# A change to a kernel

A Trainium2 kernel in raw Bass. Each change is traced through the code before it is run; then its result is given, and at the end why.

## The inputs

From the reference program:

~~~python
kernel_name = 'mk_conv_preact_d2_conv_nhwc128_r4_1607e8'
~~~

The reference program's inputs, by name, type and shape:

~~~text
x: float32 [1, 96, 96, 32]
L0_conv_mask: float32 [1, 96, 96]
L0_conv_ln_gamma: float32 [32]
L0_conv_ln_beta: float32 [32]
L0_conv_w_bias: float32 [4, 32]
L0_conv_wq: float32 [4, 32, 32]
L0_conv_wk: float32 [4, 32, 32]
L0_conv_wv: float32 [4, 32, 32]
L0_conv_wg: float32 [4, 32, 32]
L0_conv_bg: float32 [4, 32]
L0_conv_wo: float32 [32, 128]
L0_conv_bo: float32 [32]
L1_conv_mask: float32 [1, 96, 96]
L1_conv_ln_in_w: float32 [32]
L1_conv_ln_in_b: float32 [32]
L1_conv_a_g_w: float32 [32, 32]
L1_conv_a_g_b: float32 [32]
L1_conv_a_p_w: float32 [32, 32]
L1_conv_a_p_b: float32 [32]
L1_conv_b_g_w: float32 [32, 32]
L1_conv_b_g_b: float32 [32]
L1_conv_b_p_w: float32 [32, 32]
L1_conv_b_p_b: float32 [32]
L1_conv_g_w: float32 [32, 32]
L1_conv_g_b: float32 [32]
L1_conv_ln_out_w: float32 [32]
L1_conv_ln_out_b: float32 [32]
L1_conv_z_w: float32 [32, 32]
L1_conv_z_b: float32 [32]
~~~

## The kernel

This version passes the check below. Parts that the changes do not touch are left out, as marked.

~~~python
from contextlib import ExitStack
import concourse.bass as bass
from concourse import mybir
N = 96
C = 32
H = 4
HD = H * C
COPIES = 4
P = 128
TOKENS = N * N
GROUP = 4
BLOCKS = N // GROUP
GN = GROUP * N
CHUNKS = 4
CB = BLOCKS // CHUNKS
BODY = 8
SLOTS = 4
GATES = 3
VALUES = 2
# ... lines 20 to 25 stand in the diff
EPS = 1e-5
INF = 1e9
def triangle_kernel(nc, x, mask0, gamma0, beta0, w_bias, wq, wk, wv, wg, bg, wo, bo,
                    mask1, ln_in_w, ln_in_b, a_g_w, a_g_b, a_p_w, a_p_b, b_g_w, b_g_b, b_p_w, b_p_b,
                    g_w, g_b, ln_out_w, ln_out_b, z_w, z_b, out):
# ... lines 31 to 36 left out
    with ctx:
        def sb(name, shape, dt=f32):
            return ctx.enter_context(nc.sbuf_tensor(name, shape, dt))
        def sem(name):
            return ctx.enter_context(nc.semaphore(name))
        maps = sb("maps", [N, 3, BLOCKS, GROUP, C])
        xt = maps[:, 0]
        res = sb("res", [N, BLOCKS, GROUP, C])
        work = maps[:, 1]
        square = maps[:, 2]
        gate_sb = sb("gate_sb", [N, BLOCKS, GROUP, C])
        x_stack = sb("x_stack", [P, GROUP, BLOCKS, N], f32r)
# ... lines 49 to 63 left out
        tri_in2 = sb("tri_in2", [C, C])
        wz_in = sb("wz_in", [C, C])
        bg_col = sb("bg_col", [HD, 1])
        bg_half = sb("bg_half", [HD, 1])
        bo_row = sb("bo_row", [N, C])
# ... lines 69 to 75 stand in the diff
        mask_parts = sb("mask_parts", [N, 2, H, N])
        mask1_t = sb("mask1_t", [N, N])
        w_all = sb("w_all", [P, 3 * HD + H + 6 + C])
        w_hi = sb("w_hi", [P, 3 * HD], f32r)
        wa_st = sb("wa_st", [P, HD], f32r)
# ... lines 81 to 101 stand in the diff
        bias_lo = sb("bias_lo", [P, 2, GROUP, H, N], f32r)
        neg_max = sb("neg_max", [N, BODY, H])
        den = sb("den", [N, BODY, H])
        rden = sb("rden", [N, BODY, H])
        probs = sb("probs", [N, SLOTS, H, N])
# ... lines 107 to 111 left out
        SHARED = max(3 * BLOCKS * N, 2 * C * N + BLOCKS * N)
        shared = sb("shared", [P, SHARED])
        x_t = shared[:, 0:BLOCKS * N].rearrange("p (b j) -> p b j", j=N)
        raw_t = x_t
        centered_t = shared[:, BLOCKS * N:2 * BLOCKS * N].rearrange("p (b j) -> p b j", j=N)
        squares_t = shared[:, 2 * BLOCKS * N:3 * BLOCKS * N].rearrange("p (b j) -> p b j", j=N)
        x_parts = shared[:, BLOCKS * N:3 * BLOCKS * N].rearrange("p (t b j) -> p t b j", t=2, j=N)
        ab = shared[0:N, 0:2 * C * N].rearrange("k (t h i) -> k t h i", t=2, h=C)
        zn_t = shared[:, 2 * C * N:2 * C * N + BLOCKS * N].rearrange("p (b j) -> p b j", j=N)
        tn_t = zn_t
# ... lines 122 to 129 left out
        z_const = free[0:N, 0:HD]
        z_centering = free[:, HD:2 * HD]
        z_scaled = free[:, 2 * HD:3 * HD]
        z_centered = free[:, 3 * HD:4 * HD]
        beta_wide = free[:, 4 * HD:4 * HD + N]
# ... lines 135 to 142 stand in the diff
        banks = [psum[:, n * BANK:(n + 1) * BANK] for n in range(8)]
        bank_ug = banks[0]
        bank_v = banks[1]
        bank_w = banks[7]
        bank_stat = banks[6]
        bank_t = banks[2]
        bank_o = banks[3]
        bank_s = banks[4:8]
        x_loaded = [sem(f"x_loaded{f}") for f in range(GROUP)]
        weights_loaded = sem("weights_loaded")
        weights2_loaded = sem("weights2_loaded")
# ... lines 154 to 156 left out
        consts_made = sem("consts_made")
# ... lines 158 to 164 left out
        prep2_copied = sem("prep2_copied")
# ... lines 166 to 179 left out
        centering_ready = sem("centering_ready")
        d_done = sem("d_done")
        d_squared = sem("d_squared")
        normed = sem("normed")
        centered = sem("centered")
# ... lines 185 to 191 stand in the diff
        z_prep_mm = sem("z_prep_mm")
        z_prep_copied = sem("z_prep_copied")
        gate_scaled = sem("gate_scaled")
        const_gated = sem("const_gated")
        root_inverted = sem("root_inverted")
# ... lines 197 to 208 left out
        u_lo = sem("u_lo")
        staged = [sem(f"staged{n}") for n in range(2)]
# ... lines 211 to 213 left out
        g_ready = sem("g_ready")
# ... lines 215 to 227 left out
        proj_done = sem("proj_done")
        gates_ready = sem("gates_ready")
        ab_ready = sem("ab_ready")
        tri_done = sem("tri_done")
        tri_copied = sem("tri_copied")
        tn_ready = sem("tn_ready")
        z_done = sem("z_done")
        out_ready = sem("out_ready")
        stored = sem("stored")
# ... lines 237 to 266 stand in the diff
        def raw_bank(q, layer):
# ... lines 268 to 285 stand in the diff
            at = slice(n * CB, (n + 1) * CB)
            return eng.tensor_tensor(tri_centered[:, at], tri_t[:, at],
                                     tok[:, 1, at].unsqueeze(2).to_broadcast([N, CB, C, GROUP]), ALU.subtract)
        def scale_gates(eng, q):
            at = slice(4 * q, 4 * q + 4)
            return eng.tensor_tensor(gate_sb[:, at], gate_sb[:, at],
                                     tok[:, 3, at].unsqueeze(3).to_broadcast([N, 4, GROUP, C]), ALU.mult)
        block = ctx.enter_context(nc.Block())
        @block.sync
        def _(sp):
            for f in range(GROUP):
                sp.dma_start(xt[:, :, f, :],
                             x[0, f * BLOCKS:(f + 1) * BLOCKS].rearrange("b j c -> j b c")).then_inc(x_loaded[f], 16)
            for n, v in enumerate(norm_rows):
                sp.dma_start(norm_in[n:n + 1, :], row(v)).then_inc(weights_loaded, 16)
            sp.dma_start(mask1_in[:, :], mask1[0]).then_inc(weights2_loaded, 16)
            sp.dma_start(tri_in2[:, :], b_p_w).then_inc(weights2_loaded, 16)
            sp.dma_start(wz_in[:, :], z_w).then_inc(weights2_loaded, 16)
# ... lines 304 to 315 stand in the diff
            sp.wait_ge(transposed, QUADS)
            sp.wait_ge(biased, CHUNKS)
            for t in range(2):
                sp.dma_start(mask_flat[t * GROUP:(t + 1) * GROUP],
                             mask_parts[:, t].rearrange("i h k -> i (h k)")).then_inc(mask_spread, 16)
            sp.wait_ge(bias_copied, QUADS)
            for h in range(H):
# ... lines 323 to 333 stand in the diff
                        sp.dma_start(
                            u_st[k * C:(k + 1) * C, p].bitcast(f32).rearrange("c h f k -> c h (f k)"),
                            u_split[:, p, t].bitcast(f32)).then_inc(staged[p], 16)
            def step_sp(r, m):
                if m % GROUP or not live(r, m + GROUP):
                    return
                g = group(r, m) + 1
                need(sp, scores_done, GROUP * (g - 1))
                stage(g, par(m + GROUP))
                if m == 0 and live(r, BODY + GROUP * (FIRST_STACK - 2)):
                    need(sp, stacked_more, 16 * COPIES * r)
                    stack(2 * r + FIRST_STACK, 2, stacked_more)
            sp.wait_ge(stacked, 16 * COPIES)
# ... lines 347 to 353 stand in the diff
                for f in range(GROUP):
                    sp.dma_start(out[0, f * BLOCKS:(f + 1) * BLOCKS][at].rearrange("b j c -> j b c"),
                                 square[:, at, f, :]).then_inc(stored, 16)
            sp.wait_ge(stored, 16 * STORES * GROUP)
        @block.gpsimd
        def _(pool):
# ... lines 360 to 366 left out
            for n, at in enumerate(zeros):
                pool.memset(at, 0.0).then_inc(zeroed, 1)
                pool.wait_ge(zeroed, n + 1)
            pool.wait_ge(weights_loaded, WEIGHT_DMAS)
            over_heads = mask_v[:, None, :].to_broadcast([N, H, N])
            pool.tensor_scalar(mask_v[:, :], mask_in[:, :], -1.0, INF, ALU.add, ALU.mult).then_inc(mask_split, 1)
# ... lines 373 to 379 left out
            for n in range(CHUNKS):
                rows = slice(n * CB, (n + 1) * CB)
                pool.tensor_tensor(res[:, rows], xt[:, rows], bo_row[:, None, None, :].to_broadcast([N, CB, GROUP, C]),
                                   ALU.add).then_inc(biased, 1)
            def normalise(r, m):
                if not live(r, m):
                    return
                pool.wait_ge(rden_ready, BODY * r + m + 1)
# ... lines 388 to 417 stand in the diff
        @block.scalar
        def _(act):
            act.dma_start(mask_in[:, :], mask0[0]).then_inc(weights_loaded, 16)
            act.dma_start(wq_in[:, :, :], wq.rearrange("h d c -> d h c")).then_inc(weights_loaded, 16)
            act.dma_start(wk_in[:, :, :], wk.rearrange("h d c -> d h c")).then_inc(weights_loaded, 16)
# ... lines 423 to 427 left out
            act.dma_start(bo_row[:, :], row(bo).to_broadcast([N, C])).then_inc(weights_loaded, 16)
            def raw_copy(q, layer):
                act.wait_ge(raw_transposed, QUADS * layer + q + 1)
                act.activation(raw_t[:, 4 * q:4 * q + 4].rearrange("p b j -> p (b j)"),
                               banks[raw_bank(q, layer)][:, 0:GN], ACT.Copy,
# ... lines 433 to 435 left out
            def norm_front(layer):
                for q in range(layer and RAW_EARLY, QUADS):
# ... lines 438 to 441 left out
                act.activation(squares_t, raw_t, ACT.Square, bias=stat[:, QUADS + 1:QUADS + 2],
                               accum_out=stat[:, QUADS + 2:QUADS + 3]).then_inc(chan_squared, 1)
# ... lines 444 to 446 left out
                act.activation(stat[:, QUADS + 4:QUADS + 5], stat[:, QUADS + 3:QUADS + 4],
                               ACT.Sqrt).then_inc(root_ready, 1)
                for q in range(QUADS):
                    act.wait_ge(d_done, QUADS * layer + q + 1)
                    act.activation(work[:, 4 * q:4 * q + 4].rearrange("j b f c -> j (b f c)"),
                                   banks[q][0:N, :], ACT.Square).then_inc(d_squared, 1)
# ... lines 453 to 460 left out
            def first_weights():
                act.wait_ge(weights_loaded, WEIGHT_DMAS)
                act.activation(wq_in[:, :, :], wq_in[:, :, :], ACT.Copy, scale=float(C) ** -0.5).then_inc(wq_scaled, 1)
                act.activation(w_wide[0:H], wb_in[:, :].unsqueeze(2).to_broadcast([H, C, GROUP]), ACT.Copy)
                act.activation(norm_wide[:, :, :], norm_in[:, :].unsqueeze(2).to_broadcast([6, C, GROUP]),
                               ACT.Copy).then_inc(widened, 1)
            def first_copies():
                act.wait_ge(prep_mm, 1)
                act.activation(w_all[:, :], bank_w[:, 0:W_ALL], ACT.Copy).then_inc(prep_copied, 1)
                act.wait_ge(weights2_loaded, WEIGHT2_DMAS)
                act.activation(w_wide2, wz_in[:, :].unsqueeze(2).to_broadcast([C, C, GROUP]),
                               ACT.Copy).then_inc(widened, 1)
            def second_diagonals(f):
# ... lines 474 to 476 left out
                if f == GROUP - 1:
                    act.activation(mask1_t[:, :], bank_w[0:N, C:C + N], ACT.Copy).then_inc(prep2_copied, 1)
# ... lines 479 to 484 left out
            act.activation(w_all[:, 0:PW + 2], bank_w[:, 0:PW + 2], ACT.Copy).then_inc(tri_stack_copied, 1)
            act.wait_ge(consts_made, CONSTS)
            act.wait_ge(prep_copied, 1)
            for f in range(GROUP):
                act.activation(wb_diag[:, :, f], w_all[:, 3 * HD:3 * HD + H], ACT.Copy, scale=members[:, f:f + 1])
            act.activation(gb[:, :], w_all[:, 3 * HD + H:3 * HD + H + 6], ACT.Copy).then_inc(scales_ready, 1)
            act.wait_ge(scales_ready, 1)
            for b in range(QUADS + BIAS_AFTER):
                if b < QUADS:
                    act.wait_ge(transposed, b + 1)
                    act.activation(x_t[:, 4 * b:4 * b + 4, :].rearrange("p b j -> p (b j)"), banks[6 + b % 2][:, 0:GN],
                                   ACT.Identity, scale=gb[:, 0:1], bias=gb[:, 1:2]).then_inc(x_t_ready, 1)
                if b >= BIAS_AFTER:
                    q = b - BIAS_AFTER
                    act.wait_ge(bias_mm, q + 1)
                    act.activation(bias_t[:, 4 * q:4 * q + 4, :].rearrange("p b j -> p (b j)"),
                                   banks[q][0:GROUP * H, 0:GN], ACT.Copy).then_inc(bias_copied, 1)
# ... lines 502 to 504 left out
            def step_act(r, m):
                if not live(r, m):
                    if BODY * r + m - N < RAW_EARLY:
                        raw_copy(BODY * r + m - N, 1)
                    return
                s = BODY * r + m
                act.wait_ge(max_ready, s + 1)
                need(act, t_done, s + 1 - SLOTS)
                for h in range(H):
                    e = act.activation(probs[:, m % SLOTS, h], bank_s[m % 4][0:N, h * N:(h + 1) * N],
                                       ACT.Exp, bias=neg_max[:, m, h:h + 1], accum_out=den[:, m, h:h + 1])
                e.then_inc(exp_done, 1)
                if m % GROUP == 3 and live(r, m + U_AHEAD * GROUP):
                    act.wait_ge(staged[par(m + GROUP)], 16 * STAGED * uses(r, m + GROUP))
# ... lines 519 to 521 left out
            def gate_of(g, p):
                act.wait_ge(g_done, g + 1)
                act.activation(g_sb[:, p].rearrange("p i q -> p (i q)"), bank_ug[:, 0:GN], ACT.Tanh,
                               scale=0.5, bias=bg_half[:, 0:1]).then_inc(g_ready, 1)
            high_part(0, 0)
            act.activation(bg_half[:, :], bg_col[:, :], ACT.Copy, scale=0.5)
            act.activation(wo_t[:, :], w_all[:, 3 * HD + H + 6:W_ALL], ACT.Copy, scale=0.5)
            high_part(1, 1)
            act.wait_ge(bias_ready, 1)
            act.activation(bias_lo[0:N, 1], bias_lo[0:N, 0, 0:1].bitcast(f32).to_broadcast([N, GROUP, H, N]),
# ... lines 532 to 538 stand in the diff
            def zn_copy(q):
                act.wait_ge(transposed, QUADS + q + 1)
                act.activation(zn_t[:, 4 * q:4 * q + 4, :].rearrange("p b j -> p (b j)"), banks[6 + q % 2][:, 0:GN],
# ... lines 542 to 557 stand in the diff
                               banks[4 + b % 4][0:N, 0:GN].rearrange("p (h f b) -> p h f b", h=GROUP, f=GROUP),
                               ACT.Copy).then_inc(tri_copied, 1)
            for q in range(QUADS):
                act.wait_ge(block_t, q + 1)
                act.activation(tn_t[:, 4 * q:4 * q + 4, :].rearrange("p b j -> p (b j)"), banks[q % 4][:, 0:GN],
# ... lines 563 to 574 left out
        def _(dve):
# ... lines 576 to 580 left out
            def split(dst, hi, src, lows):
                return dve.scalar_tensor_tensor(dst, hi.bitcast(f32), lows, src, ALU.mult, ALU.add)
            for k in range(COPIES):
                dve.memset(lo_w[k * C:(k + 1) * C, :], -1.0 if k >= COPIES // 2 else 0.0)
            link(dve.memset(ones_r[:, :].bitcast(f32), 0.0))
            link(dve.memset(tri_b[:, :].bitcast(f32), 0.0))
            link(dve.memset(ones_r[0:2, :].bitcast(f32), 1.0))
            dve.wait_ge(ident_made, 1)
            link(dve.tensor_copy(ident_r[:, :], ident[:, 0:N]))
            dve.tensor_reduce(members[:, :], ident[:, :].rearrange("p (c f) -> p f c", f=GROUP), AX.X,
                              ALU.add).then_inc(consts_made, 1)
            dve.tensor_reduce(per_member[:, :], ident[:, :].rearrange("p (f c) -> p f c", f=GROUP), AX.X, ALU.add)
            link(dve.tensor_reduce(per_channel[:, :], ident[:, :].rearrange("p (f c) -> p c f", f=GROUP), AX.X, ALU.add))
            link(dve.tensor_scalar(per_member[:, :], per_member[:, :], 1.0 / C, None, ALU.mult))
            dve.tensor_scalar(averaging[:, :, :], per_channel[:, None, :].to_broadcast([P, GROUP, C]), 1.0 / TOKENS,
# ... lines 596 to 602 stand in the diff
            def norm_front(src, layer):
                def by_channel(n):
                    return stat[:, QUADS + n:QUADS + n + 1]
                dve.wait_ge(raw_copied, QUADS * (layer + 1))
                dve.tensor_reduce(by_channel(0), stat[:, 0:QUADS], AX.X, ALU.add).then_inc(chan_total, 1)
                dve.wait_ge(chan_mm, 2 * layer + 1)
                dve.tensor_scalar(by_channel(1), bank_stat[:, 0:1], -1.0, None, ALU.mult).then_inc(mean_ready, 1)
# ... lines 610 to 615 left out
                dve.tensor_scalar(centering_r[:, :, :], centering[:, :, :], by_channel(5), None,
                                  ALU.mult).then_inc(centering_ready, 1)
# ... lines 618 to 621 left out
                for q in range(QUADS):
                    at = slice(4 * q, 4 * q + 4)
                    dve.wait_ge(d_squared, QUADS * layer + q + 1)
                    ins = dve.tensor_reduce(tok[:, 0, at], by_layer(work, layer)[:, at].rearrange("j b c f -> j b f c"),
# ... lines 626 to 628 left out
                for q in range(QUADS):
                    at = slice(4 * q, 4 * q + 4)
                    if layer:
                        dve.tensor_tensor(square[:, at],
                                          banks[q][0:N, :].rearrange("j (b f c) -> j b f c", c=C, f=GROUP),
                                          tok[:, 3, at].unsqueeze(3).to_broadcast([N, 4, GROUP, C]),
                                          ALU.mult).then_inc(normed, 1)
                    else:
                        dve.tensor_tensor(by_blocks(square)[:, at],
                                          banks[q][0:N, :].rearrange("j (b c f) -> j b c f", c=C, f=GROUP),
                                          tok[:, 3, at].unsqueeze(2).to_broadcast([N, 4, C, GROUP]),
                                          ALU.mult).then_inc(normed, 1)
            def inverse_root(before):
                dve.tensor_scalar(tok[:, 1], tok[:, 0], 1.0 / C, EPS, ALU.mult, ALU.add).then_inc(var_ready, 1)
                dve.wait_ge(root_ready, before + 1)
                link(dve.reciprocal(tok[:, 3], tok[:, 2]))
            def z_preparation():
                dve.scalar_tensor_tensor(z_centering.rearrange("p (c f) -> p c f", f=GROUP),
                                         members[:, None, :].to_broadcast([P, C, GROUP]), -1.0 / C,
                                         ident[:, :].rearrange("p (c f) -> p c f", f=GROUP), ALU.mult, ALU.add)
                dve.tensor_scalar(z_scaled, tri_z[:, :, :].rearrange("p f c -> p (f c)"), gb[:, 4:5], None, ALU.mult)
                dve.tensor_copy(beta_wide, gb[:, 5:6].to_broadcast([P, N])).then_inc(z_prepared, 1)
            def weight_stacks():
                dve.wait_ge(prep_copied, 1)
                link(dve.tensor_copy(w_hi[:, :], w_all[:, 0:3 * HD]))
                for n, dst in enumerate((wa_st, wv_st, wg_st)):
                    to = dst[:, :] if n else dst[:, :].rearrange("p (c h) -> p h c", h=H)
                    hi, w = (t[:, n * HD:(n + 1) * HD] for t in (w_hi, w_all))
# ... lines 657 to 659 left out
            def chunk(n):
                return slice(n * CB, (n + 1) * CB)
            def tri_deviations():
# ... lines 663 to 670 left out
                dve.tensor_scalar(tok[:, 1], tok[:, 3], 1.0 / C, None, ALU.mult).then_inc(tri_mean_ready, 1)
# ... lines 672 to 679 left out
                dve.tensor_scalar(tok[:, 1], tok[:, 0], 1.0 / C, EPS, ALU.mult, ALU.add).then_inc(var_ready, 1)
# ... lines 681 to 684 left out
            for b in range(QUADS):
                at = slice(4 * b, 4 * b + 4)
                dve.wait_ge(x_t_ready, b + 1)
                link(dve.tensor_copy(x_parts[:, 0, at, :].bitcast(f32r), x_t[:, at, :]))
                dve.tensor_tensor(x_parts[:, 1, at, :].bitcast(f32r), x_t[:, at, :], x_parts[:, 0, at, :],
                                  ALU.subtract).then_inc(parts_ready, 1)
            dve.wait_ge(weights2_loaded, WEIGHT2_DMAS)
            link(dve.tensor_copy(rows_hi[:, :], rows_in[:, :]))
            split(tri_b[0:2, :], rows_hi[:, :], rows_in[:, :], lo_row[:, 0:1]).then_inc(rows_split, 1)
            def low_part(g, p):
                dve.wait_ge(u_hi, g + 1)
                dve.tensor_tensor(u_split[:, p, 1], bank_ug[:, 0:GN], u_split[:, p, 0].bitcast(f32),
                                  ALU.subtract).then_inc(u_lo, 1)
# ... lines 698 to 705 left out
            dve.tensor_copy(bias_lo[0:N, 0, 1:GROUP],
                            bias_lo[0:N, 0, 0:1].bitcast(f32).to_broadcast([N, GROUP - 1, H, N])).then_inc(bias_ready, 1)
            def minus_max(r, m):
                dve.wait_ge(scores_done, BODY * r + m + 1)
                dve.tensor_reduce(neg_max[:, m % BODY, :],
                                  bank_s[m % 4][0:N, 0:H * N].rearrange("p (h k) -> p h k", h=H),
                                  AX.X, ALU.max, negate=True).then_inc(max_ready, 1)
            def step_dve(r, m):
                s = BODY * r + m
# ... lines 715 to 719 left out
                if n == 1 and live(r, m):
                    g = group(r, m)
                    dve.wait_ge(v_done, g + 1)
                    need(dve, pv_done, GROUP * g - GROUP)
                    dve.tensor_copy(v_sb[0:N, par(m)].rearrange("p i c -> p (i c)"),
                                    bank_v[0:N, :]).then_inc(v_ready, 1)
# ... lines 726 to 734 stand in the diff
                    need(dve, pv_done, s - T_BEHIND - 1)
                    dve.tensor_copy(probs_t[0:N, (m - T_BEHIND) % 2].rearrange("p h q -> p (h q)"),
                                    bank_t[0:N, 0:H * N]).then_inc(t_ready, 1)
                if live(r, m - 1):
                    dve.wait_ge(exp_done, s)
                    at = (m - 1) % BODY
                    dve.reciprocal(rden[:, at, :], den[:, at, :]).then_inc(rden_ready, 1)
                if n == 3 and live(r, m - GROUP):
                    g, p = group(r, m - GROUP), par(m - GROUP)
                    dve.wait_ge(pv_done, GROUP * g + GROUP)
                    dve.wait_ge(g_ready, g + 1)
                    dve.scalar_tensor_tensor(o_sb[:, p].rearrange("p i q -> p (i q)"),
# ... lines 747 to 761 stand in the diff
            for q in range(QUADS):
                at = slice(4 * q, 4 * q + 4)
                dve.wait_ge(z_done, q + 1)
                need(dve, gate_scaled, q)
                link(dve.tensor_tensor(square[:, at],
                                       z_bank(q)[0:N, :].rearrange("p (b f c) -> p b f c", f=GROUP, c=C),
                                       gate_sb[:, at], ALU.mult))
                dve.tensor_tensor(square[:, at], square[:, at], res[:, at], ALU.add).then_inc(out_ready, 1)
        @block.tensor
        def _(pe):
            pe.wait_ge(ident_made, 1)
            def fourfold(bank, at, w, moving):
                for k in range(COPIES):
                    mm = pe.matmul(bank[k * C:(k + 1) * C, at], w, moving, start=True, stop=True)
                return mm
            def wide(w):
                return w.rearrange("p c f -> p (c f)")
            def raw_transposes(src, q, layer):
                for n in range(4):
                    mm = pe.transpose(banks[raw_bank(q, layer)][:, n * N:(n + 1) * N],
                                      src[:, 4 * q + n].rearrange("j f c -> j (f c)"), ident[0:N, 0:N])
                mm.then_inc(raw_transposed, 1)
            def norm_front(src, layer):
                for q in range(layer and RAW_EARLY, QUADS):
# ... lines 786 to 788 left out
                pe.matmul(bank_stat[:, 0:1], mean, stat[:, QUADS:QUADS + 1], start=True, stop=True).then_inc(chan_mm, 1)
# ... lines 790 to 792 left out
                pe.matmul(bank_stat[:, 1:2], mean, stat[:, QUADS + 2:QUADS + 3],
# ... lines 794 to 797 left out
                for q in range(QUADS):
                    for n in range(4):
                        to = banks[q][0:N, n * HD:(n + 1) * HD]
                        if layer:
                            mm = pe.matmul(to.rearrange("j (f c) -> j f c", f=GROUP), centered_t[:, 4 * q + n, :],
                                           centering_r[:, :, :].rearrange("p c f -> p f c"), start=True, stop=True)
                        else:
                            mm = pe.matmul(to, centered_t[:, 4 * q + n, :],
                                           centering_r[:, :, :].rearrange("p c f -> p (c f)"), start=True, stop=True)
                    mm.then_inc(d_done, 1)
                if layer:
                    pe.wait_ge(z_prepared, 1)
# ... lines 810 to 816 stand in the diff
                need(pe, read, q - 1)
                if layer and q == 1:
                    pe.wait_ge(z_prep_copied, 1)
                for n in range(4):
                    src = (square[:, 4 * q + n].rearrange("p f c -> p (f c)") if layer else
                           by_blocks(square)[:, 4 * q + n].rearrange("p c f -> p (c f)"))
                    mm = pe.transpose(banks[6 + q % 2][:, n * N:(n + 1) * N], src, ident[0:N, 0:N])
                mm.then_inc(transposed, 1)
            def first_weights():
                pe.wait_ge(weights_loaded, WEIGHT_DMAS)
                pe.wait_ge(wq_scaled, 1)
                for h in range(H):
                    fourfold(bank_w, slice(h * C, (h + 1) * C), wk_in[:, h, :], wq_in[:, h, :])
                fourfold(bank_w, slice(HD, 2 * HD), wv_in[:, :], ident[:, :])
                fourfold(bank_w, slice(2 * HD, 3 * HD), wg_in[:, :], ident[:, :])
# ... lines 832 to 840 left out
            pe.wait_ge(consts_made, CONSTS)
# ... lines 842 to 844 left out
            pe.wait_ge(prep2_copied, 1)
            fourfold(bank_w, slice(0, HD), tri_in[:, :], ident[:, :])
            fourfold(bank_w, slice(HD, PW), tri_in2[:, :], ident[0:C, 0:C])
            fourfold(bank_w, slice(PW, PW + 2), norm_in[:, :], ident[0:6, 2:4]).then_inc(tri_stack_mm, 1)
            pe.wait_ge(tri_stack_copied, 1)
            for b in range(QUADS + BIAS_AFTER - 1):
                if b < QUADS:
                    block_transposes(b, 0, x_t_ready)
                q = b - BIAS_AFTER + 1
                if q >= 0:
                    pe.wait_ge(x_t_ready, q + 1)
                    if not q:
                        pe.wait_ge(scales_ready, 1)
                    pe.matmul(banks[q][0:GROUP * H, 0:GN], wb_diag[:, :, :].rearrange("p h f -> p (h f)"),
# ... lines 859 to 865 stand in the diff
                pe.matmul(bank_ug[:, 0:GN], wa_st[:, :], x_block(g), start=True, stop=True).then_inc(u_done, 1)
            def scores_of(r, m):
                g, p, i = group(r, m), par(m), m % GROUP
                if i == 0:
# ... lines 870 to 876 stand in the diff
                          start=False, stop=True).then_inc(scores_done, 1)
            def step_pe(r, m):
                s = BODY * r + m
# ... lines 880 to 886 stand in the diff
                if n == 0 and live(r, m):
# ... lines 888 to 901 stand in the diff
                                       start=True, stop=True)
# ... lines 903 to 909 stand in the diff
                    if m > GROUP:
                        pe.wait_ge(stacked_more, 16 * COPIES * (r + 1))
                    if live(r, m - 2 - Y_AFTER):
                        pe.wait_ge(y_added, group(r, m - 2 - Y_AFTER) + 1)
                    u_projection(group(r, m) + U_AHEAD)
                if live(r, m - T_BEHIND):
                    pe.wait_ge(probs_ready, s - T_BEHIND + 1)
                    need(pe, t_ready, s - T_BEHIND)
                    for h in range(H):
                        mm = pe.transpose(bank_t[0:N, h * N:(h + 1) * N], probs[:, (m - T_BEHIND) % SLOTS, h, :],
                                          ident[0:N, 0:N])
                    mm.then_inc(t_done, 1)
                if live(r, m - PV_BEHIND):
# ... lines 923 to 925 left out
                    if i == 0:
                        pe.wait_ge(v_ready, g + 1)
                        need(pe, o_ready, g)
                    for h in range(H):
                        mm = pe.matmul(bank_o[h * C:(h + 1) * C, i * N:(i + 1) * N],
                                       v_sb[:, p, i, h * C:(h + 1) * C], probs_t[:, j % 2, h, :],
                                       start=True, stop=True)
                    mm.then_inc(pv_done, 1)
# ... lines 934 to 936 left out
            u_projection(1)
            pe.wait_ge(zeroed, ZEROED)
            pe.wait_ge(bias_ready, 1)
            scores_of(0, 0)
            pe.wait_ge(bias_ready, 2)
# ... lines 942 to 971 stand in the diff
                    h = b * GROUP + n
                    mm = pe.matmul(banks[4 + b % 4][0:N, n * N:(n + 1) * N], ab[:, 1, h, :], ab[:, 0, h, :],
                                   start=True, stop=True)
                mm.then_inc(tri_done, 1)
            pe.wait_ge(tri_copied, TRI_BANKS)
            for q in range(QUADS + Z_AFTER):
                if q < QUADS:
                    need(pe, tn_ready, q - 3)
                    for n in range(4):
                        mm = pe.transpose(banks[q % 4][:, n * N:(n + 1) * N],
                                          tri_t[:, 4 * q + n].rearrange("p c f -> p (c f)"), ident[0:N, 0:N])
                    mm.then_inc(block_t, 1)
                z = q - Z_AFTER
                if z >= 0:
                    pe.wait_ge(tn_ready, z + 1)
                    for n in range(4):
                        mm = pe.matmul(z_bank(z)[0:N, n * HD:(n + 1) * HD], tn_t[:, 4 * z + n, :], z_centered,
                                       start=True, stop=True)
                    mm.then_inc(z_done, 1)
# ... lines 991 to 1010 left out
~~~

## The check

Each version is built for the chip and then run in the instruction-level simulator with its race detector on. The run must end, and the outputs must be finite and agree with the reference within bounds. A version can fail by a data race, a semaphore race, a deadlock, NaN or inf, wrong values, a read of memory that it has not written, or a refusal by the build. The simulator fills memory that was never written with NaN and refuses most reads of bytes that still belong to an earlier tile.

## Change 1, to the kernel above

~~~diff
--- before.py
+++ after.py
@@ -20,6 +20,8 @@
 PW = (GATES + VALUES) * C
 BANK = 512
 QUADS = BLOCKS // 4
+TRIO = 3
+SETS = BLOCKS // TRIO
 TRI_BANKS = C // GROUP
 FIRST_STACK = 4
 STORES = 3
@@ -69,7 +71,7 @@
         norm_in = sb("norm_in", [6, C])
         norm_wide = sb("norm_wide", [6, C, GROUP])
         gb = sb("gb", [P, 6])
-        rows_in = sb("rows_in", [2, C])
+        rows_in = sb("rows_in", [2, PW + C])
         mask_in = sb("mask_in", [N, N])
         mask1_in = sb("mask1_in", [N, N])
         mask_v = sb("mask_v", [N, N])
@@ -81,21 +83,19 @@
         wv_st = sb("wv_st", [P, HD], f32r)
         wg_st = sb("wg_st", [P, HD], f32r)
         table = sb("table", [1, 4])
-        bias_rows = sb("bias_rows", [P, PW])
-        ones = sb("ones", [P, N])
         members = sb("members", [P, GROUP])
         wb_diag = sb("wb_diag", [P, H, GROUP])
         w_wide = sb("w_wide", [H, C, GROUP])
         wo_t = sb("wo_t", [HD, C])
         tri_z = sb("tri_z", [P, GROUP, C])
-        tri_b = sb("tri_b", [P, C], f32r)
-        rows_hi = sb("rows_hi", [2, C], f32r)
+        tri_b = sb("tri_b", [P, PW + C], f32r)
+        rows_hi = sb("rows_hi", [2, PW + C], f32r)
         lo_row = sb("lo_row", [2, 1])
         ones_r = sb("ones_r", [P, N], f32r)
         stat = sb("stat", [P, QUADS + 6])
         tok = sb("tok", [N, 4, BLOCKS, GROUP])
+        masked = sb("masked", [N, GROUP, TRIO, VALUES * C])
         u_split = sb("u_split", [P, 2, 2, GN], f32r)
-        xs = sb("xs", [P, 2, GROUP, N], f32r)
         u_st = sb("u_st", [P, 2, H, GROUP, N], f32r)
         pair_bias = sb("pair_bias", [N, H, N])
         bias_hi = sb("bias_hi", [P, H, N], f32r)
@@ -135,8 +135,7 @@
         gate_const = v_sb[0:N].rearrange("j s i c -> j s (i c)").rearrange("j s (b f c) -> j s b f c", f=GROUP, c=C)
         mask_flat = maps[0:2 * GROUP].rearrange("p t b f c -> p (t b f c)").rearrange(
             "p (b n) -> p b n", b=BLOCKS)
-        gates_ab, masked = (probs.rearrange("j s h k -> j (s h k)")[:, t * 3 * HD * VALUES:(t + 1) * 3 * HD * VALUES]
-                            .rearrange("j (s f c) -> j s f c", s=3, f=GROUP) for t in range(2))
+        gates_ab = probs.rearrange("j s h k -> j (s h k)").rearrange("j (s f b c) -> j s f b c", s=2, f=GROUP, b=TRIO)
         bias_t = gate_sb[0:GROUP * H].rearrange("p b f c -> p (b f c)")[:, 0:BLOCKS * N].rearrange(
             "p (b j) -> p b j", j=N)
         psum = ctx.enter_context(nc.psum_tensor("psum", [P, 8 * BANK], f32))
@@ -185,7 +184,7 @@
         squared = sem("squared")
         tri_stack_mm = sem("tri_stack_mm")
         tri_stack_copied = sem("tri_stack_copied")
-        gates_masked = sem("gates_masked")
+        values_masked = sem("values_masked")
         tri_mean_ready = sem("tri_mean_ready")
         last_centered = sem("last_centered")
         z_prepared = sem("z_prepared")
@@ -237,30 +236,25 @@
         def row(v):
             return v.rearrange("(o c) -> o c", o=1)
         def need(eng, s, value):
-            if not isinstance(value, int) or value > 0:
+            if value > 0:
                 eng.wait_ge(s, value)
         tri_weights = [a_g_w, b_g_w, g_w, a_p_w]
-        tri_biases = [a_g_b, b_g_b, g_b, a_p_b, b_p_b]
+        tri_biases = [a_g_b, b_g_b, g_b, a_p_b, b_p_b, z_b]
         norm_rows = [gamma0, beta0, ln_in_w, ln_in_b, ln_out_w, ln_out_b]
         S_AHEAD, T_BEHIND, PV_BEHIND = 2, 3, 4
         U_AHEAD = 3
         Y_AFTER = 2 * GROUP + 1
         STEPS = N - GROUP + Y_AFTER + 2
         def live(r, m):
-            return 0 <= BODY * r + m < N if isinstance(r, int) else True
+            return 0 <= BODY * r + m < N
         def group(r, m):
             return r * (BODY // GROUP) + m // GROUP
         def par(m):
             return (m // GROUP) % 2
         def uses(r, m):
             return r + m // BODY + 1
-        def run_steps(eng, step):
-            for m in range(BODY):
-                step(0, m)
-            with eng.Fori(1, N // BODY - 2) as r:
-                for m in range(BODY):
-                    step(r, m)
-            for s in range(N - 2 * BODY, STEPS):
+        def run_steps(step):
+            for s in range(STEPS):
                 step(s // BODY, s % BODY)
         BIAS_AFTER = 3
         RAW_EARLY = 4
@@ -268,18 +262,20 @@
             return (q + 4 * layer) % 8
         ZN_AHEAD = 4
         Z_AFTER = 2
-        CONST_EARLY = 3
         W_ALL = 3 * HD + H + 6 + C
-        CONSTS = 5
-        STAGED = 6
+        CONSTS = 4
+        STAGED = 5
         ZEROED = 4
         WEIGHT_DMAS = 16 * (9 + len(norm_rows))
-        WEIGHT2_DMAS = 16 * (4 + len(tri_weights) + len(tri_biases))
-        def projection_bank(b, f):
-            return GROUP * (b % 2) + f
-        def projections(b, at):
-            n = projection_bank(b, 0)
-            return psum[0:N, n * BANK:(n + GROUP) * BANK].rearrange("p (f x) -> p f x", f=GROUP)[:, :, at]
+        WEIGHT2_DMAS = 16 * (3 + len(tri_weights) + len(tri_biases))
+        def projection_bank(n, f):
+            return banks[GROUP * (n % 2) + f]
+        def projections(n, at):
+            first = GROUP * (n % 2)
+            outs = psum[0:N, first * BANK:(first + GROUP) * BANK].rearrange("p (f x) -> p f x", f=GROUP)[:, :, 0:TRIO * PW]
+            return outs.rearrange("p f (b c) -> p f b c", b=TRIO)[:, :, :, at]
+        def trio(n):
+            return slice(TRIO * n, TRIO * n + TRIO)
         def z_bank(q):
             return banks[4 + q] if q < 4 else banks[q - 2]
         def center_chunk(eng, n):
@@ -304,12 +300,11 @@
             for n, w in enumerate(tri_weights):
                 sp.dma_start(tri_in[n * C:(n + 1) * C, :], w).then_inc(weights2_loaded, 16)
             for n, v in enumerate(tri_biases):
-                sp.dma_start(bias_rows[0:P:C, n * C:(n + 1) * C], row(v).to_broadcast([GROUP, C])).then_inc(weights2_loaded, 16)
-            sp.dma_start(rows_in[:, :], row(z_b).to_broadcast([2, C])).then_inc(weights2_loaded, 16)
+                sp.dma_start(rows_in[:, n * C:(n + 1) * C], row(v).to_broadcast([2, C])).then_inc(weights2_loaded, 16)
             def stack(at, blocks, done):
                 for k in range(COPIES):
-                    sp.dma_start(x_stack[k * C:(k + 1) * C, :, bass.ds(at, blocks), :].bitcast(f32).rearrange("c f b j -> c f (b j)"),
-                                 x_parts[:, k % 2, bass.ds(at, blocks), :].rearrange("p b j -> p (b j)")).then_inc(done, 16)
+                    sp.dma_start(x_stack[k * C:(k + 1) * C, :, at:at + blocks, :].bitcast(f32).rearrange("c f b j -> c f (b j)"),
+                                 x_parts[:, k % 2, at:at + blocks, :].rearrange("p b j -> p (b j)")).then_inc(done, 16)
             sp.wait_ge(parts_ready, FIRST_STACK // 4)
             stack(0, FIRST_STACK, stacked)
             sp.wait_ge(mask_split, 3)
@@ -323,11 +318,8 @@
                 sp.dma_start(pair_bias[:, h, :], bias_t[h * GROUP:(h + 1) * GROUP]).then_inc(bias_spread, 16)
             sp.wait_ge(zeroed, ZEROED)
             def stage(g, p):
-                sp.dma_start(xs[:, p].bitcast(f32),
-                             x_stack[:, :, bass.ds(g, 1), :].rearrange("p f b j -> p f (b j)").bitcast(f32)
-                             ).then_inc(staged[p], 16)
                 sp.dma_start(bias_lo[N:N + 2, p].bitcast(f32).rearrange("t f h k -> t f (h k)"),
-                             mask_flat[:, bass.ds(g, 1), :]).then_inc(staged[p], 16)
+                             mask_flat[:, g:g + 1, :]).then_inc(staged[p], 16)
                 for t, split_done in enumerate((u_hi, u_lo)):
                     sp.wait_ge(split_done, g + 1)
                     for k in (2 * t, 2 * t + 1):
@@ -347,7 +339,7 @@
             sp.wait_ge(mask_spread, 32)
             stage(0, 0)
             sp.wait_ge(parts_ready, QUADS)
-            run_steps(sp, step_sp)
+            run_steps(step_sp)
             for n in range(STORES):
                 at = slice(n * BLOCKS // STORES, (n + 1) * BLOCKS // STORES)
                 sp.wait_ge(out_ready, (n + 1) * QUADS // STORES)
@@ -388,30 +380,19 @@
                 pool.tensor_tensor(probs[:, m % SLOTS], probs[:, m % SLOTS],
                                    rden[:, m, :].unsqueeze(2).to_broadcast([N, H, N]),
                                    ALU.mult).then_inc(probs_ready, 1)
-            run_steps(pool, normalise)
-            pool.wait_ge(prep2_copied, 1)
-            for b in range(BLOCKS):
-                pool.wait_ge(gates_ready, 2 * b + 1)
-                need(pool, ab_ready, b - 2)
-                pool.tensor_tensor(masked[:, b % 3], gates_ab[:, b % 3],
-                                   mask1_t[:, :].rearrange("p (f b) -> p f b", f=GROUP)[:, :, b:b + 1]
-                                   .to_broadcast([N, GROUP, VALUES * C]), ALU.mult).then_inc(gates_masked, 1)
+            run_steps(normalise)
             pool.wait_ge(z_prep_copied, 1)
-            pool.wait_ge(gates_ready, 2 * BLOCKS)
-            def gate_constant(q):
+            for q in range(QUADS):
                 at = slice(4 * q, 4 * q + 4)
+                pool.wait_ge(gates_ready, 2 * -(-(4 * q + 4) // TRIO))
                 constant = z_const.rearrange("j (f c) -> j f c", f=GROUP)[:, None, :, :].to_broadcast([N, 4, GROUP, C])
                 pool.tensor_tensor(gate_const[:, q % 2], gate_sb[:, at], constant, ALU.mult).then_inc(const_gated, 1)
                 pool.wait_ge(const_gated, 2 * q + 1)
                 pool.tensor_tensor(res[:, at], res[:, at], gate_const[:, q % 2], ALU.add).then_inc(const_gated, 1)
                 pool.wait_ge(const_gated, 2 * q + 2)
-            for q in range(CONST_EARLY):
-                gate_constant(q)
             pool.wait_ge(tri_mean_ready, 1)
             for n in range(CHUNKS // 2, CHUNKS):
                 center_chunk(pool, n).then_inc(last_centered, 1)
-            for q in range(CONST_EARLY, QUADS):
-                gate_constant(q)
             pool.wait_ge(root_inverted, 1)
             for q in range(1, QUADS):
                 scale_gates(pool, q).then_inc(gate_scaled, 1)
@@ -532,7 +513,7 @@
                            ACT.Copy).then_inc(bias_copy, 1)
             act.wait_ge(staged[0], 16 * STAGED)
             high_part(2, 0)
-            run_steps(act, step_act)
+            run_steps(step_act)
             load_table(2, ACT.Sqrt)
             norm_front(1)
             load_table(3, ACT.Sigmoid)
@@ -542,16 +523,15 @@
                                ACT.Identity, scale=w_all[:, PW:PW + 1], bias=w_all[:, PW + 1:PW + 2]).then_inc(zn_ready, 1)
             for q in range(ZN_AHEAD):
                 zn_copy(q)
-            for b in range(BLOCKS):
-                if b == 1:
+            for n in range(SETS):
+                if n == 1:
                     for q in range(ZN_AHEAD, QUADS):
                         zn_copy(q)
-                act.wait_ge(proj_done, b + 1)
-                need(act, gates_masked, b - 2)
-                act.activation(gates_ab[:, b % 3],
-                               projections(b, slice(0, VALUES * C)), ACT.Sigmoid).then_inc(gates_ready, 1)
-                act.activation(gate_sb[:, b],
-                               projections(b, slice(VALUES * C, GATES * C)), ACT.Sigmoid).then_inc(gates_ready, 1)
+                act.wait_ge(values_masked, n + 1)
+                need(act, ab_ready, n - 1)
+                act.activation(gates_ab[:, n % 2], projections(n, slice(0, VALUES * C)), ACT.Sigmoid).then_inc(gates_ready, 1)
+                act.activation(gate_sb[:, trio(n)].rearrange("j b f c -> j f b c"),
+                               projections(n, slice(VALUES * C, GATES * C)), ACT.Sigmoid).then_inc(gates_ready, 1)
             for b in range(TRI_BANKS):
                 act.wait_ge(tri_done, b + 1)
                 act.activation(tri_t[:, :, b * GROUP:(b + 1) * GROUP, :].rearrange("p b h f -> p h f b"),
@@ -596,7 +576,6 @@
                               None, ALU.mult).then_inc(consts_made, 1)
             dve.tensor_tensor(centering[:, :, :], ident[:, :].rearrange("p (f c) -> p c f", f=GROUP),
                               per_member[:, None, :].to_broadcast([P, C, GROUP]), ALU.subtract).then_inc(consts_made, 1)
-            dve.memset(ones[:, :], 1.0).then_inc(consts_made, 1)
             dve.tensor_scalar(lo_row[:, :], ident[0:2, 1:2], -1.0, None, ALU.mult)
             link(dve.memset(ident_r[N:P, :].bitcast(f32), 0.0))
             dve.memset(ident_r[N:N + 2, :].bitcast(f32), 1.0).then_inc(consts_made, 1)
@@ -726,9 +705,9 @@
                 if n == 2 and live(r, m - 1 - Y_AFTER):
                     g = group(r, m - 1 - Y_AFTER)
                     dve.wait_ge(y_done, g + 1)
-                    dve.wait_ge(g_ready, min(g + 3, BLOCKS) if isinstance(r, int) else g + 3)
+                    dve.wait_ge(g_ready, min(g + 3, BLOCKS))
                     dve.wait_ge(biased, CHUNKS)
-                    rows = res[:, bass.ds(g, 1)].rearrange("p b f c -> p (b f c)")
+                    rows = res[:, g:g + 1].rearrange("p b f c -> p (b f c)")
                     dve.tensor_tensor(rows, bank_ug[0:N, GN:BANK], rows, ALU.add).then_inc(y_added, 1)
                 if live(r, m - T_BEHIND):
                     dve.wait_ge(t_done, s - T_BEHIND + 1)
@@ -747,15 +726,20 @@
                                              g_sb[:, p].rearrange("p i q -> p (i q)"), 1.0, bank_o[:, 0:GN],
                                              ALU.add, ALU.mult).then_inc(o_ready, 1)
             minus_max(0, 0)
-            run_steps(dve, step_dve)
+            run_steps(step_dve)
             dve.wait_ge(y_added, BLOCKS)
             norm_front(res, 1)
-            for b in range(BLOCKS):
-                dve.wait_ge(gates_ready, 2 * b + 2)
-                dve.wait_ge(gates_masked, b + 1)
-                dve.tensor_tensor(ab.rearrange("k t h (f b) -> k f (t h) b", f=GROUP)[:, :, :, b],
-                                  projections(b, slice(GATES * C, PW)), masked[:, b % 3],
-                                  ALU.mult).then_inc(ab_ready, 1)
+            dve.wait_ge(prep2_copied, 1)
+            mask_rows = mask1_t[:, :].rearrange("p (f b) -> p f b", f=GROUP)
+            for n in range(SETS):
+                dve.wait_ge(proj_done, n + 1)
+                dve.tensor_tensor(masked[:, :, :, :], projections(n, slice(GATES * C, PW)),
+                                  mask_rows[:, :, trio(n)].unsqueeze(3).to_broadcast([N, GROUP, TRIO, VALUES * C]),
+                                  ALU.mult).then_inc(values_masked, 1)
+                dve.wait_ge(values_masked, n + 1)
+                dve.wait_ge(gates_ready, 2 * n + 1)
+                dve.tensor_tensor(ab.rearrange("k t h (f b) -> k f b (t h)", f=GROUP)[:, :, trio(n)],
+                                  masked[:, :, :, :], gates_ab[:, n % 2], ALU.mult).then_inc(ab_ready, 1)
             tri_deviations()
             dve.wait_ge(const_gated, 2 * QUADS)
             link(scale_gates(dve, 0))
@@ -810,7 +794,7 @@
                     z_weights = tri_z[:, :, :].rearrange("p f c -> p (f c)")
                     pe.matmul(bank_w[:, 0:HD], z_centering, z_scaled, start=True, stop=True)
                     pe.matmul(bank_w[0:N, HD:2 * HD], ones_r[:, :],
-                              tri_b[:, None, :].to_broadcast([P, GROUP, C]), start=True, stop=False)
+                              tri_b[:, None, PW:PW + C].to_broadcast([P, GROUP, C]), start=True, stop=False)
                     pe.matmul(bank_w[0:N, HD:2 * HD], beta_wide, z_weights, start=False, stop=True).then_inc(z_prep_mm, 1)
             def block_transposes(q, layer, read):
                 pe.wait_ge(normed, QUADS * layer + q + 1)
@@ -859,7 +843,7 @@
                               x_t[:, 4 * q:4 * q + 4, :].rearrange("p b j -> p (b j)"),
                               start=True, stop=True).then_inc(bias_mm, 1)
             def x_block(g):
-                return x_stack[:, :, bass.ds(g, 1), :].rearrange("p f b j -> p f (b j)")
+                return x_stack[:, :, g:g + 1, :].rearrange("p f b j -> p f (b j)")
             def u_projection(g):
                 need(pe, u_lo, g)
                 need(pe, g_ready, g - 2)
@@ -870,7 +854,7 @@
                     pe.wait_ge(staged[p], 16 * STAGED * uses(r, m))
                 need(pe, exp_done, BODY * r + m - 3)
                 scores = bank_s[m % 4][0:N, 0:H * N]
-                pe.matmul(scores, xs[:, p, i, :], u_st[:, p, :, i, :], start=True, stop=False)
+                pe.matmul(scores, x_stack[:, i, g, :], u_st[:, p, :, i, :], start=True, stop=False)
                 pe.matmul(scores, ident_r[:, :], bias_hi[:, :, :].rearrange("p h k -> p (h k)"),
                           start=False, stop=False)
                 pe.matmul(scores, ident_r[:, :], bias_lo[:, p, i].rearrange("p h k -> p (h k)"),
@@ -880,7 +864,7 @@
                 n = m % GROUP
                 if live(r, m + S_AHEAD):
                     scores_of(r, m + S_AHEAD)
-                if isinstance(r, int) and N <= s < N + RAW_EARLY:
+                if N <= s < N + RAW_EARLY:
                     pe.wait_ge(exp_done, s - 3)
                     pe.wait_ge(y_added, 4 * (s - N) + 4)
                     raw_transposes(res, s - N, 1)
@@ -888,14 +872,14 @@
                     g, p = group(r, m), par(m)
                     need(pe, v_ready, g)
                     for i in range(GROUP):
-                        mm = pe.matmul(bank_v[0:N, i * HD:(i + 1) * HD], xs[:, p, i, :], wv_st[:, :],
+                        mm = pe.matmul(bank_v[0:N, i * HD:(i + 1) * HD], x_stack[:, i, g, :], wv_st[:, :],
                                        start=True, stop=True)
                     mm.then_inc(v_done, 1)
                 if n == 1 and live(r, m - Y_AFTER):
                     g, p = group(r, m - Y_AFTER), par(m - Y_AFTER)
                     pe.wait_ge(o_ready, g + 1)
-                    pe.wait_ge(u_lo, min(g + 5, BLOCKS) if isinstance(r, int) else g + 5)
-                    pe.wait_ge(g_ready, min(g + 2, BLOCKS) if isinstance(r, int) else g + 2)
+                    pe.wait_ge(u_lo, min(g + 5, BLOCKS))
+                    pe.wait_ge(g_ready, min(g + 2, BLOCKS))
                     need(pe, y_added, g)
                     for i in range(GROUP):
                         mm = pe.matmul(bank_ug[0:N, GN + i * C:GN + (i + 1) * C], o_sb[:, p, i, :], wo_t[:, :],
@@ -903,7 +887,7 @@
                     mm.then_inc(y_done, 1)
                 if n == 1 and live(r, m):
                     g = group(r, m)
-                    pe.wait_ge(u_lo, min(g + 3, BLOCKS) if isinstance(r, int) else g + 3)
+                    pe.wait_ge(u_lo, min(g + 3, BLOCKS))
                     need(pe, g_ready, g)
                     pe.matmul(bank_ug[:, 0:GN], wg_st[:, :], x_block(g), start=True, stop=True).then_inc(g_done, 1)
                 if n == 3 and live(r, m + U_AHEAD * GROUP):
@@ -942,30 +926,31 @@
             scores_of(0, 1)
             u_projection(2)
             pe.wait_ge(bias_copy, 1)
-            run_steps(pe, step_pe)
+            run_steps(step_pe)
             pe.wait_ge(y_added, BLOCKS)
             norm_front(res, 1)
-            def project(b):
-                need(pe, ab_ready, b - 1)
+            def project(n):
+                need(pe, gates_ready, 2 * (n - 1))
                 for f in range(GROUP):
-                    pe.matmul(banks[projection_bank(b, f)][0:N, 0:PW], ones[f * C:f * C + 1, :],
-                              bias_rows[f * C:f * C + 1, :], start=True, stop=False)
-                for f in range(GROUP):
-                    at = slice(f * C, (f + 1) * C)
-                    mm = pe.matmul(banks[projection_bank(b, f)][0:N, 0:PW], zn_t[at, b, :], w_all[at, 0:PW],
-                                   start=False, stop=True)
+                    pe.matmul(projection_bank(n, f)[0:N, 0:TRIO * PW], ones_r[:, :],
+                              tri_b[:, None, 0:PW].to_broadcast([P, TRIO, PW]), start=True, stop=False)
+                for b in range(TRIO):
+                    for f in range(GROUP):
+                        at = slice(f * C, (f + 1) * C)
+                        mm = pe.matmul(projection_bank(n, f)[0:N, b * PW:(b + 1) * PW], zn_t[at, TRIO * n + b, :],
+                                       w_all[at, 0:PW], start=False, stop=b == TRIO - 1)
                 mm.then_inc(proj_done, 1)
             for q in range(ZN_AHEAD):
                 block_transposes(q, 1, zn_ready)
-            for b in range(BLOCKS):
-                if b == 0:
+            for n in range(SETS):
+                if n == 0:
                     pe.wait_ge(zn_ready, 1)
-                if b == 1:
+                if n == 1:
                     for q in range(ZN_AHEAD, QUADS):
                         block_transposes(q, 1, zn_ready)
                     pe.wait_ge(zn_ready, QUADS)
-                project(b)
-            pe.wait_ge(ab_ready, BLOCKS)
+                project(n)
+            pe.wait_ge(ab_ready, SETS)
             for b in range(TRI_BANKS):
                 need(pe, tri_copied, b - 3)
                 for n in range(GROUP):
~~~

### Trace

1. Hunks in order.
- Constants: TRIO=3, SETS=24/3=8.
- SBUF: rows_in, tri_b and rows_hi widen from 32 to PW+C=192 columns. bias_rows, ones and xs go; a standalone masked [96,4,3,64] comes.
- Views: gates_ab now covers all of probs as two slots.
- Semaphores: gates_masked becomes values_masked.
- Helpers: `need`, `live` and `run_steps` lose the dynamic loop. CONSTS 5→4, STAGED 6→5, WEIGHT2_DMAS is redefined. projection_bank and projections are redefined, and trio is new.
- SP: bias loads go to rows_in; the xs copy is gone; slices are static.
- Pool: the masking loop goes and the gate constants run together.
- ACT: sigmoids go per set of three blocks, gated by values_masked and ab_ready.
- DVE: the ones memset goes; it now does masking and the product.
- PE: reads x_stack in place of xs; bias comes through ones_r and tri_b; projections per set; wait on ab_ready SETS.

2. Counts. consts_made increments left: members, averaging, centering and the ident_r memset, four in all. Weight DMAs: mask1, tri_in2, wz_in, four weights and six biases give 13, equal to 3+4+6. A stage issues one bias_lo DMA and four u_st DMAs, so 5. All three constants agree.

3. Unrolling. STEPS=96-4+9+2=103. The old loop took r=1..9 with live always true. With static tests, s=9 gives live(1,1-9), step 0, true; s=72 gives 72+16=88<96, so stack(22,2); s=80 gives 96, no stack. The steps match.

4. Is x_stack block g landed before PE reads it in scores? u_projection(2r+4) at m=7 follows `pe.wait_ge(stacked_more, 16 * COPIES * (r + 1))`, and u_projection(2r+5) comes later on PE. Scores of g need u_st staged from u_split, so u_projection(g) precedes them on PE. Blocks 0 to 3 come under `stacked`, which the left-out PE lines before u_projection(1) must cover as the old x_block reads required. x_stack is not rewritten in the printed lines. The index [:, i, g, :] gives [128,96], the contents of the old xs[:, p, i, :].

5. Bias operand. lo_row is 0 for row 0 and -1 for row 1, so tri_b rows 0 and 1 hold the rounded bias and its remainder; other rows are memset to zero. ones_r is 1 in rows 0 and 1. The product is bias for all 96 outputs. The shape [128,3,160] gives 480 columns, within one 512-column bank. The z part reads columns 160:192, where z_b is entry 5. tri_b is read by the z matmul earlier on PE, so project finds it written.

6. Accumulation. For each bank the bias matmul has start=True over 480 columns, setting written bits; three zn matmuls with start=False add to disjoint 160-column pieces. Each bank f takes its zn matmuls from row tile f only. Values agree.

7. Views. probs has 4*4*96=1536 elements per partition; 2*4*3=24 leaves 64 = VALUES*C. In ab, t steps 3072 and h steps 96, so (t h) merges to 64 with step 96; f steps 24, b steps 1: three free dims. projections steps 512, 160, 1. The DVE mask product has one PSUM input and one SBUF input, which the Trainium skill's PSUM page allows.

8. Growth in SBUF: masked 3072 plus 3*640=1920 is 4992 bytes; removed 640+384+3072=4096. Net 896 bytes, small.

9. masked has one slot. `dve.wait_ge(values_masked, n + 1)` covers the read after the write. The next write of masked, n+1, follows the read of n on the same DVE queue with no wait. The Vector page describes the next operation as starting after the last input is consumed, so the write trails the read. Not a clear fault.

10. gates_ab slot n%2: ACT waits ab_ready n-1, so the product of set n-2 is done. For n=2 this is 1, for n=7 it is 6. Closed.

11. Bank reuse among sets. project(n) waits gates_ready 2(n-1). For n=2: 2, so both sigmoids of set 0 have read banks 0-3. ACT had waited values_masked 1, so DVE has read them too. For n=7: 12, covering set 5. Closed within the set loop.

12. Progress. PE project(0) needs zn_ready 1 (blocks 0-2 lie in quad 0). DVE masks, ACT gates, DVE multiplies; ACT then copies quads 4 and 5 at n=1, PE having issued their transposes before project(1). Set 2 on ACT needs ab_ready 1. No cycle. Pool: q=0 waits gates_ready 4 (sets 0 and 1 cover blocks 0-3), q=5 waits 16; ACT does not wait on Pool here.

13. Who frees the banks for the triangle product? After the sets PE runs `pe.wait_ge(ab_ready, SETS)`, then for b=0 `need(pe, tri_copied, b - 3)` is -3 and gives no wait, then the matmul writes banks[4 + 0]. Set 7 lies in first=4*(7%2)=4, banks 4 to 7. Its readers are: DVE masking (ordered before ab_ready 8 on DVE), the first sigmoid on columns 0:64 (gates_ready 15), and the second sigmoid on columns 64:96 into gate_sb (gates_ready 16).

14. ab_ready 8 follows `dve.wait_ge(gates_ready, 2 * n + 1)`, with n=7: 15. That is the first sigmoid only. The old code waited `2 * b + 2`, which covered both. PE's own last gates_ready wait is 12, in project(7). No printed line makes PE wait for gates_ready 16 before banks 4 to 7 are written; the loop from the wait to the matmul is printed whole. Pool does wait for 16, but nothing of that reaches PE here.

15. So ACT's second sigmoid of set 7 reads banks 4-7 on partitions 0-95, while PE's first four triangle groups write columns 0:384 of those same banks and partitions, overlapping columns 64:96. The DVE product runs beside that sigmoid, so timing may often separate the two, but no semaphore does. The PSUM page treats a TensorE write beside a ScalarE read of one bank and quadrant as a collision.

16. Other ends: tri group b=4 needs tri_copied 1, after ACT's queue passed the sigmoid. Banks 0-3 of set 6 are rewritten only after tri_copied TRI_BANKS. Those are ordered.

17. Weighing: counts, shapes, values and progress hold. The unordered pair in steps 14 and 15 exists on every schedule, and a race detector should report it. The single masked slot ranks far below. The forecast is a data race on PSUM banks 4-7 between ACT's last gate sigmoid and PE's triangle matmuls.

Verdict before the run: it fails with a data race (chance of passing: 5 in 100).

### Result

The version failed with a data race.

~~~text
RaceCondition: Single-core race (core 0)
WRITE(masked) without proper synchronization with prior op READ(masked) which is DVE instruction #467, but this WRITE is only synchronized with DVE instructions through #466.
Prior Instruction I-2619 : DVE TensorTensor wait:S[gates_ready]>=1 out=[dt.float32@shared_set:[[8448, 96], [24, 4], [1, 3], [96, 64]]] in=[dt.float32@masked_set:[[768, 96], [1, 768]], dt.float32@probs_set:[[1536, 96], [1, 768]]] op=AluOpType.mult  update:S[ab_ready]++1
Current Instruction I-2621 : DVE TensorTensor wait:S[proj_done]>=2 out=[dt.float32@masked_set:[[768, 96], [1, 768]]] in=[dt.float32@psum_set+2144:[[4096, 96], [512, 4], [160, 3], [1, 64]], dt.float32@mask1_t_set+3:[[96, 96], [24, 4], [1, 3], [0, 64]]] op=AluOpType.mult  update:S[values_masked]++1
~~~

## Trying a fix

The message names DVE instruction I-2621, the masking of set 1, which carries `proj_done` >= 2 and overwrites all 768 elements per partition of `masked`. I-2619, the product of set 0, reads them and increments `ab_ready`. DVE waits only on `values_masked`, `gates_ready` and `proj_done`, none of which covers that read; queue order is no completion. Step 9 of the trace saw this pair and dismissed it. The move to one standalone `masked` slot, written and read by DVE, set it off. A repair can make set n wait for `ab_ready` n before masking. Separately, steps 13 to 15 find that PE may write banks 4 to 7 while ACT's last sigmoid reads them: `ab_ready` 8 proves only `gates_ready` 15, so PE must wait for 16.

~~~diff
--- before.py
+++ after.py
@@ -734,4 +734,5 @@
             for n in range(SETS):
                 dve.wait_ge(proj_done, n + 1)
+                need(dve, ab_ready, n)
                 dve.tensor_tensor(masked[:, :, :, :], projections(n, slice(GATES * C, PW)),
                                   mask_rows[:, :, trio(n)].unsqueeze(3).to_broadcast([N, GROUP, TRIO, VALUES * C]),
@@ -952,4 +953,5 @@
                 project(n)
             pe.wait_ge(ab_ready, SETS)
+            pe.wait_ge(gates_ready, 2 * SETS)
             for b in range(TRI_BANKS):
                 need(pe, tri_copied, b - 3)
~~~

Before set n, `ab_ready` n proves that all earlier products have finished reading `masked`; each was issued earlier on DVE, so the wait closes no cycle. ACT makes exactly 16 `gates_ready` increments and none needs the triangle product, so the PE wait is reachable and orders both sigmoids before banks 4 to 7 are rewritten. No storage changes. The remaining risk is a fault further on, in left-out aliases or lines that the first race hid. Chance of passing: 85 in 100.

The patched version passed the check.

The pass confirms that the race on `masked` is gone. It does not prove the `gates_ready` wait, which no run tested alone; the patched version was not run on a chip. Both waits order real accesses, so the patch is a cure. Two slots of `masked`, with a wait for `ab_ready` n-1, would by the same count order the reuse of each slot.

## Why change 1 failed

The rule is the checker's, as the message shows: a later DVE write is not ordered after an earlier DVE read by queue order alone. Before change 1, `masked[:, b % 3]` had three slots, and Pool waited `need(pool, ab_ready, b - 2)` before reuse.

For the PSUM banks the rule is that TensorE must be ordered after every earlier reader of the same bank and quadrant before it writes there. The old DVE loop supplied it with `dve.wait_ge(gates_ready, 2 * b + 2)`, ahead of the last `ab_ready`.

Whether a chip would be harmed by the first race is unclear. The Trainium skill's VectorE page says the next op does not start until the pipe empties, but also that an unheld one starts earlier. Its stale cases are reads after writes.

The trace in hindsight. The forecast of a data race was right, but by another cause than the one reported: steps 13 to 15 chose ACT's last sigmoid against PE's triangle matmuls.

Step 9, "so the write trails the read. Not a clear fault": no semaphore orders them. Step 17, "ranks far below": it was reported first.

Step 13, "second sigmoid on columns 64:96": it reads 64:96, 224:256 and 384:416. The same step's "first sigmoid on columns 0:64" is short in the same way: it reads 0:64, 160:224 and 320:384. Step 15, "overlapping columns 64:96": 224:256 overlaps too.

The second fault follows from the printed lines, but no run reported it. The patched version lacks it, through `pe.wait_ge(gates_ready, 2 * SETS)`. Step 4 leaned on left-out lines for blocks 0 to 3.

To carry over. When a buffer loses slots or its writer moves to another engine, find the semaphore that reports each read complete and check that the next write of the same bytes waits for it, or for something ordered after it; under this checker, DVE queue order does not count. When a wait is weakened, check also which later writes relied on it for their readers.
